# A change to a kernel

A Trainium2 kernel in raw Bass. Each change is traced through the code before it is run; then its result is given, and at the end why.

## The inputs

From the reference program:

~~~python
kernel_name = 'mk_macaron_d2_jaxref_r8_be6ae6'
~~~

The reference program's inputs, by name, type and shape:

~~~text
L0_attn_x: float32 [16, 512, 128]
L0_attn_WQ: float32 [128, 128]
L0_attn_WK: float32 [128, 128]
L0_attn_WV: float32 [128, 128]
L0_ffn_Wg: float32 [128, 8]
L0_ffn_bg: float32 [8]
L0_ffn_W1: float32 [8, 128, 512]
L0_ffn_b1: float32 [8, 512]
L0_ffn_W2: float32 [8, 512, 128]
L0_ffn_b2: float32 [8, 128]
L1_attn_W_in: float32 [512, 128]
L1_attn_conv_w1: float32 [256, 4]
L1_attn_conv_b1: float32 [256]
L1_attn_conv_w2: float32 [256, 4]
L1_attn_conv_b2: float32 [256]
L1_attn_conv_gates: float32 [2]
L1_attn_W_x: float32 [96, 256]
L1_attn_W_dt: float32 [256, 64]
L1_attn_b_dt: float32 [256]
L1_attn_A_log: float32 [256, 16]
L1_attn_D_param: float32 [256]
L1_attn_W_out: float32 [128, 256]
L1_ffn_gate_w: float32 [128, 8]
L1_ffn_w1: float32 [8, 128, 512]
L1_ffn_b1: float32 [8, 512]
L1_ffn_w2: float32 [8, 512, 128]
L1_ffn_b2: float32 [8, 128]
L1_ffn_gamma: float32 [128]
L1_ffn_beta: float32 [128]
~~~

## The kernel

This version passes the check below. Parts that the changes do not touch are left out, as marked.

~~~python
import concourse.bass as bass
from concourse import mybir
from contextlib import ExitStack
F32 = mybir.dt.float32
BF16 = mybir.dt.bfloat16
I32 = mybir.dt.int32
U32 = mybir.dt.uint32
ALU = mybir.AluOpType
ACT = mybir.ActivationFunctionType
AX = mybir.AxisListType
P = 128
BATCH, SEQ, D = 16, 512, 128
TOKENS = BATCH * SEQ
TILES = TOKENS // P
SEQ_TILES = SEQ // P
EXPERTS, TOPK, HIDDEN = 8, 2, 512
FT = HIDDEN // P
BLOCK = 256
BANK = 512
# ... lines 20 to 24 left out
ROW = D + 1 + TOPK
NOWHERE = TOPK * TOKENS
SPREAD = BLOCK // P
# ... lines 28 to 37 left out
INNER, STATES, RANK, TAPS = 256, 16, 64, 4
DT = INNER // P
PAD = 2 * (TAPS - 1)
class Chain:
    def __init__(self, eng, sem):
        self.eng, self.sem, self.n, self.base = eng, sem, 0, None
    def turn(self, i, per, turns):
        self.base, self.start, self.per, self.turns = i * per, self.n, per, turns
    def leave(self):
        assert self.n - self.start == self.per, (self.n - self.start, self.per)
        self.n = self.start + self.per * self.turns
        self.base = None
    def link(self, ins):
# ... lines 51 to 54 left out
        self.eng.wait_ge(self.sem, at if self.base is None else self.base + at)
    def __call__(self, ins):
        straight(self.link(ins))
def straight(*parts):
    for part in parts:
        for _ in part:
            pass
def then(*parts):
    for part in parts:
        yield from part
def weave(*parts):
    parts = list(parts)
    while parts:
# ... lines 68 to 73 stand in the diff
    def __init__(self, nc, name):
        self.nc, self.name, self.ctx, self.sems = nc, name, ExitStack(), []
    def sem(self, n):
        self.sems.append(self.nc.alloc_semaphore(f"{self.name}_{n}"))
        return self.sems[-1]
    def sb(self, n, shape, dtype=F32):
        return self.ctx.enter_context(self.nc.sbuf_tensor(f"{self.name}_{n}", shape, dtype))
# ... lines 81 to 94 left out
def sequences(eng, body, chain=None, links=0, steps=BATCH, tail=1):
    turns = (steps - 3 - tail) // 2
# ... lines 97 to 107 left out
class Norm:
    def __init__(self, st, k, name, double=False, tiles=SEQ_TILES, cut=None):
        self.k, self.w, self.cut = k, 2 if double else 1, cut or (lambda s: (s * tiles, tiles))
        self.asked, self.logged, self.rooted, self.begun = (st.sem(f"{name}_{n}") for n in ("asked", "logged", "rooted", "begun"))
        self.stats = st.sb(f"{name}_stats", [P, tiles, 6])
        self.scaled = st.sem(f"{name}_scaled")
        self.mean, self.odd, self.var, self.shift, self.back = (st.sb(f"{name}_{n}", [P, tiles]) for n in ("mean", "odd", "var", "shift", "back"))
        self.shifted, self.root, self.newton, self.rstd = (st.sb(f"{name}_{n}", [P, self.w, tiles]) for n in ("shifted", "root", "newton", "rstd"))
# ... lines 116 to 126 left out
        yield from chain.link(nc.vector.scalar_tensor_tensor(out=o, in0=o, scalar=0.25, in1=o, op0=ALU.mult, op1=ALU.mult))
        yield from chain.link(nc.vector.scalar_tensor_tensor(out=v, in0=v, scalar=1.0 / D, in1=o, op0=ALU.mult, op1=ALU.add))
        last = nc.vector.tensor_scalar(w[:, 0, :], v, EPS, None, ALU.add)
# ... lines 130 to 132 left out
    def act_root(self, nc, act, s):
        T = self.cut(s)[1]
        act.wait_ge(self.asked, s + 1)
        nc.scalar.activation(self.root[:, :, 0:T], self.shifted[:, :, 0:T], ACT.Ln).then_inc(self.logged, 1)
        act.wait_ge(self.logged, s + 1)
        nc.scalar.activation(self.root[:, :, 0:T], self.root[:, :, 0:T], ACT.Exp, scale=-0.5).then_inc(self.rooted, 1)
    def dve_finish(self, nc, dve, chain, s):
        T = self.cut(s)[1]
        root, newton, shifted, rstd = (v[:, :, 0:T] for v in (self.root, self.newton, self.shifted, self.rstd))
        dve.wait_ge(self.rooted, s + 1)
        yield from chain.link(nc.vector.scalar_tensor_tensor(out=newton, in0=root, scalar=-0.5, in1=root, op0=ALU.mult, op1=ALU.mult))
        yield from chain.link(nc.vector.tensor_tensor(newton, newton, shifted, ALU.mult))
        yield from chain.link(nc.vector.scalar_tensor_tensor(out=rstd, in0=newton, scalar=1.5, in1=root, op0=ALU.add, op1=ALU.mult))
# ... lines 146 to 148 left out
    def act_apply(self, nc, act, out, s):
        t0, T = self.cut(s)
        act.wait_ge(self.scaled, s + 1)
        for j in range(T):
            last = nc.scalar.activation(out[:, j, 0:D], rows_of(self.k.X, t0 + j), ACT.Identity, bias=self.shift[:, j:j + 1], scale=self.rstd[:, self.w - 1, j:j + 1])
        return last
class Router:
    def __init__(self, st, k, first, psT, psL, psP, sizes=None):
        self.k, self.first, self.psT, self.psL, self.psP = k, first, psT, psL, psP
        self.sizes, self.whole = sizes, sizes is not None
        T = self.tiles = max(sizes) if sizes else SEQ_TILES
        places = [P, 1, TILES] if sizes else [P, 2, T]
        self.norm = Norm(st, k, "r", double=not first, tiles=T, cut=self.cut)
        self.normed, self.flipped, self.turned, self.scored, self.centred = map(st.sem, ("r_normed", "r_flipped", "r_turned", "r_scored", "r_centred"))
        self.exped, self.chosen, self.placed, self.rowed, self.taken = map(st.sem, ("r_exped", "r_chosen", "r_placed", "r_rowed", "r_taken"))
        self.scattered = [st.sem(f"r_scattered{i}") for i in range(1 if self.whole else 2)]
        self.zeroed, self.tabled = st.sem("r_zeroed"), st.sem("r_tabled")
        self.xn = st.sb("r_xn", places + [ROW])
# ... lines 167 to 173 left out
        self.run = st.sb("r_run", [P, TOPK * EXPERTS])
# ... lines 175 to 193 left out
        last = n.dve_scales(nc, s)
# ... lines 195 to 208 left out
    def pe_1a(self, nc, pe, s, b):
        psT, xn = self.psT(b), self.rows(s, b)
        pe.wait_ge(self.normed, s + 1)
        for j in range(self.cut(s)[1]):
            last = nc.tensor.transpose(psT[:, j * P:(j + 1) * P], xn[:, j, 0:D], self.k.ident[:, :])
        last.then_inc(self.flipped, 1)
    def pe_1b(self, nc, pe, s, b):
        psL = self.psL(b)
        pe.wait_ge(self.turned, s + 1)
        for j in range(self.cut(s)[1]):
            last = nc.tensor.matmul(psL[:, j * EXPERTS:(j + 1) * EXPERTS], self.xnT[:, j * P:(j + 1) * P], self.k.gate_w[:, 0 if self.first else 1, :], start=True, stop=True)
        last.then_inc(self.scored, 1)
# ... lines 221 to 240 left out
    def act_2(self, nc, act, s):
        T = self.cut(s)[1]
        act.wait_ge(self.centred, s + 1)
        nc.scalar.activation(self.prob[:, 0:T, :], self.L[:, 0:T, :], ACT.Exp).then_inc(self.exped, 1)
# ... lines 245 to 283 left out
    def links(self):
        return (3, 2, 11 + 2, 3) if self.first else (3 + 1, 1, 11 + 2, 3)
    def pool_start(self, pool):
        self.last_row = pool.to_reg(DUMP - 1)
    def pool(self, pool, s, b):
        for i in range(self.copies(s)):
            self.pool_one(pool, s, b, i)
    def pool_one(self, pool, s, b, i):
        if i == 0:
            pool.wait_ge(self.rowed, s + 1)
            pool.sem_inc(self.taken, 1)
        pool.indirect_dma_start(out=self.k.xslots[:, :], out_offset=bass.IndirectOffsetOnAxis(ap=self.ids(s, b)[:, i:i + 1].bitcast(U32), axis=0),
                                in_=self.rows(s, b)[:, i // 2, :], in_offset=None, bounds_check=self.last_row, oob_is_err=False).then_inc(self.scattered[0 if self.whole else b], 16)
# ... lines 297 to 299 left out
        n1, start, length, nblk, end, before, ones = (st.sb(f"r_{n}", [P, E]) for n in names)
# ... lines 301 to 368 left out
    def __init__(self, st, k, source, tiles=SEQ_TILES, cut=None):
        self.k, self.source, self.cut = k, source, cut or (lambda s: (s * tiles, tiles))
        self.arrived = [st.sem(f"t_arrived{i}") for i in range(2)]
        self.taken, self.summed = st.sem("t_taken"), st.sem("t_summed")
        self.store = st.sb("t_rows", [P, 2, tiles, TOPK * D])
# ... lines 374 to 401 left out
STEPS = [SEQ_TILES, SEQ_TILES] + [2 * SEQ_TILES] * (TILES // SEQ_TILES // 2 - 1)
def route_stage(nc, k, name, source, first, x=None, here=(), blank=(), w=None):
    with Stage(nc, name) as st:
        st.sems.extend(here)
        psT, psL, psP = st.pb("psT", [P, 2 * SEQ_TILES * P]), st.pb("psL", [P, 2, BANK]), st.pb("psP", [P, BANK])
        R = Router(st, k, first, lambda b: psT[:, :], lambda b: psL[:, b % 2, :], lambda b: psP[:, :], STEPS)
        G = Take(st, k, source, max(STEPS), R.cut) if source is not None else None
        psG = st.pb("psG", [P, 2 * SEQ_TILES * D]) if G else None
        empty = st.sb("empty", [P, SPREAD * ROW])
        blanked, linked, cleared, loaded, gated, exped = map(st.sem, ("blanked", "linked", "cleared", "loaded", "gated", "exped"))
        if blank:
            nothing = st.sb("nothing", [P, BLOCK])
        if w:
            tap, gmax = st.sb("tap", [P, 2, TAPS, INNER]), st.sb("gmax", [P, 1])
        last = len(STEPS) - 1
        block = st.block()
        @block.vector
        def _(dve):
# ... lines 420 to 424 left out
            def stats(s):
                if G:
                    G.dve_sum(nc, dve, s, psG)
                else:
                    dve.wait_ge(here[s], 16)
                straight(R.norm.dve_stats(nc, chain, s))
# ... lines 431 to 441 left out
            if w:
                dve.wait_ge(loaded, 7 * 16)
                for c in range(2):
                    for t in range(TAPS):
                        nc.vector.tensor_tensor(k.Wtap[:, c, t, :], k.Win[:, 0:INNER], tap[:, c, t, :], ALU.mult)
                for dt in range(DT):
                    nc.vector.tensor_scalar(k.diag[:, dt, :], k.ident[:, :], k.col[:, dt, 3:4], None, ALU.mult)
                chain(nc.vector.tensor_reduce(gmax[:, :], k.gates[:, :], AX.X, ALU.max))
                nc.vector.tensor_scalar(k.gates[:, :], k.gates[:, :], gmax[:, :], None, ALU.subtract).then_inc(gated, 1)
# ... lines 451 to 457 stand in the diff
            act.preload_act_table_set("natural_log_exp_and_others")
            def head(s):
                R.norm.act_root(nc, act, s)
# ... lines 461 to 514 left out
        G = Take(st, k, source)
        linked, added, saved = st.sem("linked"), st.sem("added"), st.sem("saved")
# ... lines 517 to 539 left out
        loaded, zeroed, cleared = map(st.sem, ("loaded", "zeroed", "cleared"))
        empty = st.sb("empty", [P, SPREAD * ROW])
# ... lines 542 to 577 left out
        sem, sb, pb = st.sem, st.sb, st.pb
# ... lines 579 to 581 left out
        x_flipped, xT_ready, h_summed, h_ready, y_summed, y_biased, y_ready, weighed, g_ready, sent = map(
            sem, ("x_flipped", "xT_ready", "h_summed", "h_ready", "y_summed", "y_biased", "y_ready", "weighed", "g_ready", "sent"))
# ... lines 584 to 589 left out
        H = sb("H", [P, 2, FT, BLOCK])
        yr = sb("yr", [P, RING, SPREAD, D])
        psX = pb("psX", [P, BANK])
        psH = pb("psH", [P, FT, BANK])
        psY = pb("psY", [P, 2, BANK])
# ... lines 595 to 700 left out
def attention_stage(nc, k, wqkv, source):
    with Stage(nc, "att") as st:
        sem, sb, pb = st.sem, st.sb, st.pb
        w_ready, linked, normed, flipped, turned, q_summed, k_summed, v_summed, qk_ready, v_ready = map(
            sem, ("w_ready", "linked", "normed", "flipped", "turned", "q_summed", "k_summed", "v_summed", "qk_ready", "v_ready"))
        scored, topped, exped, p_flipped, p_turned, summed, added, holed, cleared = map(
            sem, ("scored", "topped", "exped", "p_flipped", "p_turned", "summed", "added", "holed", "cleared"))
        W = sb("W", [P, 3, P])
        xn = sb("xn", [P, 4, D])
# ... lines 710 to 713 left out
        top, ntop, total, inv = (sb(n, [P, SEQ_TILES]) for n in ("top", "ntop", "total", "inv"))
        empty = sb("empty", [P, SPREAD * ROW])
# ... lines 716 to 718 left out
        psR = pb("psR", [P, SEQ])
        G = Take(st, k, source)
        N = Norm(st, k, "n")
        R = Router(st, k, True, lambda b: psT[:, :], lambda b: psR[:, 0:4 * EXPERTS], lambda b: psR[:, 256:])
# ... lines 723 to 730 left out
        there = lambda s, d: not isinstance(s, int) or 0 <= s + d < BATCH
        positive = lambda count: not isinstance(count, int) or count > 0
# ... lines 733 to 735 left out
            def body(s, b, turn, first, last):
                if there(s, -2):
                    R.pool(pool, s - 2, b)
# ... lines 739 to 840 left out
            def normal(s):
                N.act_apply(nc, act, xn, s).then_inc(normed, 1)
# ... lines 843 to 911 left out
        def _(dve):
# ... lines 913 to 915 left out
            def stats(s, b, turn):
                yield from G.dve(nc, dve, chain, s, b, turn)
                yield from N.dve_stats(nc, chain, s)
            def normalize(s):
                yield from N.dve_finish(nc, dve, chain, s)
                N.dve_scales(nc, s).then_inc(N.scaled, 1)
# ... lines 922 to 931 left out
            def finish(s, i):
# ... lines 933 to 942 left out
            def body(s, b, turn, first, last):
                before, ahead, older = there(s, -1), there(s, 2), there(s, -2)
# ... lines 945 to 953 left out
            sequences(dve, body, chain, 2 * (3 * ST + 2 + 4 + 3 + 4 + sum(R.links())), tail=3)
            s, b = BATCH - 1, 1
            straight(finish(s, 2), R.dve_2a(nc, dve, chain, s - 1, 0), finish(s, 3))
            weave(R.dve_2b(nc, dve, chain, s - 1, 0), renormalize(s))
# ... lines 958 to 969 stand in the diff
        absv, soft = pre[:, 0:DT, :], pre[:, DT:, :]
        zs, xc, delta = (sb(n, [P, 2, DT, SEQ]) for n in ("zs", "xc", "delta"))
        low = sb("low", [RANK + 2 * STATES, SEQ])
        v, rest = sb("v", [P, DT, SEQ]), sb("rest", [P, DT, SEQ])
        RA, RH, RP = 4, 4, 4
        dA, H, HC = (sb(n, [P, r, DT, SEQ]) for n, r in (("dA", RA), ("H", RH), ("HC", RP)))
        ST, NB = SEQ_TILES, STATES
        SKIP = 9
        CHUNK, SLOTS = 2, 4
        CHUNKS = STATES // CHUNK
        BC = sb("BC", [P, SLOTS, 2, CHUNK, SEQ])
        empty = dA[:, 0, :, :].rearrange("p a t -> p (a t)")[:, 0:SPREAD * ROW]
        psA, psX, ux = pb("psA", [P, SEQ]), pb("psX", [P, DT, SEQ]), pb("ux", [P, DT, SEQ])
        psR, psY = pb("psR", [P, SEQ]), pb("psY", [P, DT, SEQ])
# ... lines 984 to 1013 stand in the diff
                sp.wait_ge(low_ready, s + 1)
                sp.dma_start(k.bc_rows[b], low[RANK:, :]).then_inc(rows_out, 16)
                sp.wait_ge(rows_out, s * 16 + 16)
                both = k.bc_rows[b].rearrange("(a k n) t -> a k n t", a=1, k=2)
                for c in range(CHUNKS):
                    if s > 0 or c >= SLOTS:
                        sp.wait_ge(hc_ready, s * NB + (c - SLOTS + 1) * CHUNK)
                    sp.dma_start(BC[:, c % SLOTS, :, :, :], both[:, :, c * CHUNK:(c + 1) * CHUNK, :].to_broadcast([P, 2, CHUNK, SEQ])).then_inc(bc_ready[c % SLOTS], 16)
                if s + 3 < BATCH:
                    G.load(sp, s + 3)
            for s in range(3):
                G.load(sp, s)
            for s in range(BATCH):
                spread(s, s % 2)
# ... lines 1028 to 1056 stand in the diff
            def steps(s, dt):
                if dt == 0:
                    pe.wait_ge(low_ready, s + 1)
# ... lines 1060 to 1157 stand in the diff
                    act.wait_ge(dt_summed, s * DT + dt + 1)
                    nc.scalar.activation(absv[:, dt, :], psA[:, :], ACT.Abs, bias=col[:, dt, 2:3]).then_inc(abs_ready, 1)
                    nc.scalar.activation(v[:, dt, :], psA[:, :], ACT.Relu, bias=col[:, dt, 2:3]).then_inc(v_half if dt == 0 else v_ready, 1)
                act.wait_ge(abs_ready, s * DT + DT)
                nc.scalar.activation(soft, absv, ACT.Exp, scale=-1.0).then_inc(u_ready, 1)
                act.wait_ge(u_ready, s + 1)
                nc.scalar.activation(rest[:, :, :], soft, ACT.Identity, bias=1.0).then_inc(one_ready, 1)
# ... lines 1165 to 1347 stand in the diff
    with ExitStack() as ctx:
        sb = lambda n, s, t=F32: ctx.enter_context(nc.sbuf_tensor(n, s, t))
        k.X = sb("X", [P, TILES, D])
        k.ident = sb("ident", [P, P])
        k.ident_bf = sb("ident_bf", [P, P], BF16)
        k.before = sb("before", [P, P], BF16)
        k.causal = sb("causal", [P, P], BF16)
        k.ones = sb("ones", [P, P], BF16)
        k.small = sb("small", [P, SMALL])
# ... lines 1357 to 1359 left out
        k.token, k.slot = sb("token", [P, TILES]), sb("slot", [P, SPREAD])
        k.pad_row = sb("pad_row", [P, EXPERTS], I32)
        k.middle = sb("middle", [P, NBLK])
# ... lines 1363 to 1368 stand in the diff
        k.xslots = nc.dram_tensor("xslots", [DUMP + BLOCK, ROW], F32, kind="Internal").ap()
        back = {n: nc.dram_tensor(f"{n}_back", [NOWHERE, D], F32, kind="Internal").ap() for n in "abcd"}
        here = [nc.alloc_semaphore(f"x_here{i}") for i in range(len(STEPS))]
# ... lines 1372 to 1382 left out
def kernel(**inputs):
# ... lines 1384 to 1420 left out
    for name, v in arrays.items():
        v = np.ascontiguousarray(v)
        given[f"in_{name}"] = v
        args.append(nc.dram_tensor(f"in_{name}", v.shape, mybir.dt.from_np(v.dtype), kind="ExternalInput").ap())
    args.append(nc.dram_tensor("out", (TOKENS, D), F32, kind="ExternalOutput").ap())
    macaron_kernel(nc, *args)
    return run(nc, [given], core_ids=[0]).results[0]["out"].reshape(BATCH, SEQ, D)
~~~

## The check

Each version is built for the chip and then run in the instruction-level simulator with its race detector on. The run must end, and the outputs must be finite and agree with the reference within bounds. A version can fail by a data race, a semaphore race, a deadlock, NaN or inf, wrong values, a read of memory that it has not written, or a refusal by the build. The simulator fills memory that was never written with NaN and refuses most reads of bytes that still belong to an earlier tile. The race detector takes semaphore waits and drains, with what follows from them, as order. Queue order serves between TensorE's matmuls and transposes, except in the row-tile case below; on another engine it does not order a compute instruction's write after an earlier compute instruction's read, whatever the distance. It also counts as data races, when nothing orders them, two engines on one PSUM bank and 32-partition quadrant, reads included; two matmuls from different row tiles of one tiling mode into one bank and quadrant; and two Pool instructions in which different Q7 cores both read or both write the same 16 partitions, the cores being counted from each operand's start partition. A wait on an engine's compute instruction covers its earlier compute instructions. Most reads of SBUF or PSUM bytes last written under another tensor's name are refused, padding included.

## Change 1, to the kernel above

~~~diff
--- before.py
+++ after.py
@@ -68,6 +68,19 @@
         for part in list(parts):
             if next(part, parts) is parts:
                 parts.remove(part)
+class Between:
+    def __init__(self):
+        self.parts = []
+    def begin(self, part):
+        if next(part, self) is not self:
+            self.parts.append(part)
+    def step(self):
+        for part in list(self.parts):
+            if next(part, self) is self:
+                self.parts.remove(part)
+    def finish(self):
+        while self.parts:
+            self.step()
 class Core:
     pass
 class Stage:
@@ -451,7 +464,9 @@
                 dve.wait_ge(exped, 2)
                 chain(nc.vector.tensor_reduce(gmax[:, :], k.gates[:, :], AX.X, ALU.add))
                 chain(nc.vector.reciprocal(gmax[:, :], gmax[:, :]))
-                nc.vector.tensor_scalar(k.gates[:, :], k.gates[:, :], gmax[:, :], None, ALU.mult)
+                chain(nc.vector.tensor_scalar(k.gates[:, :], k.gates[:, :], gmax[:, :], None, ALU.mult))
+                for c in range(2):
+                    nc.vector.tensor_scalar(k.mixer[:, c, :], k.ident[:, :], k.gates[:, c:c + 1], None, ALU.mult)
                 nc.vector.tensor_scalar(k.A[:, :, :], k.A[:, :, :], -1.0, None, ALU.mult)
         @block.scalar
         def _(act):
@@ -958,12 +973,10 @@
             weave(R.dve_2c(nc, dve, chain, s - 1, 0), R.dve_0(nc, dve, chain, s, b, s // 2))
             straight(R.dve_2a(nc, dve, chain, s, b), R.dve_2b(nc, dve, chain, s, b), R.dve_2c(nc, dve, chain, s, b))
             R.dve_tables(nc, dve, chain, st)
-CONV_STEPS = {1: 0, 2: 1, 3: 2, 4: 3, 5: 4, 6: 5}
-EMPTY_STEPS = {n + 1: g for n, g in CONV_STEPS.items()}
 def scan_stage(nc, k, source):
     with Stage(nc, "ssm") as st:
         sem, sb, pb = st.sem, st.sb, st.pb
-        Win, Wtap, Wx, Wdt, Wout, col, gates, A, diag = k.Win, k.Wtap, k.Wx, k.Wdt, k.Wout, k.col, k.gates, k.A, k.diag
+        Win, Wtap, Wx, Wdt, Wout, col, A, diag, mixer = k.Win, k.Wtap, k.Wx, k.Wdt, k.Wout, k.col, k.A, k.diag, k.mixer
         xn = sb("xn", [P, 4, D])
         hT = sb("hT", [P, PAD + SEQ])
         pre = sb("pre", [P, 2 * DT, SEQ])
@@ -984,30 +997,19 @@
         bc_ready, rows_out = [sem(f"bc_ready{i}") for i in range(SLOTS)], sem("rows_out")
         G, N = Take(st, k, source), Norm(st, k, "n")
         R = Router(st, k, False, lambda b: psR[:, :], lambda b: psR[:, 0:4 * EXPERTS], lambda b: psR[:, 256:])
-        (linked, setup, normed, flipped, turned, fronted, emptied, silu_done, halved, mixed, projected, low_ready, one_ready, dt_summed, v_ready,
-         abs_ready, u_ready, l_ready, delta_ready, ux_ready) = map(sem, "linked setup normed flipped turned fronted emptied silu_done halved mixed projected low_ready one_ready dt_summed v_ready abs_ready u_ready l_ready delta_ready ux_ready".split())
-        dA_ready, dBx_done, h_ready, hc_ready, y_summed, y_ready, out_summed, added, cleared, z_done, h_half, dBx_half, v_half = map(
-            sem, "dA_ready dBx_done h_ready hc_ready y_summed y_ready out_summed added cleared z_done h_half dBx_half v_half".split())
+        linked, setup, normed, flipped, turned, fronted, emptied, z_fronted, z_done, silu_done, mixes, mixed = map(
+            sem, "linked setup normed flipped turned fronted emptied z_fronted z_done silu_done mixes mixed".split())
+        projected, low_ready, one_ready, dt_summed, v_half, v_ready, abs_ready, u_ready, l_ready, rest_ready, sized, delta_ready, ux_ready = map(
+            sem, "projected low_ready one_ready dt_summed v_half v_ready abs_ready u_ready l_ready rest_ready sized delta_ready ux_ready".split())
+        dA_ready, dBx_half, dBx_done, h_half, h_ready, hc_ready, y_summed, y_ready, out_summed, added, cleared = map(
+            sem, "dA_ready dBx_half dBx_done h_half h_ready hc_ready y_summed y_ready out_summed added cleared".split())
         block = st.block()
-        positive = lambda count: not isinstance(count, int) or count > 0
-        there = lambda s, d: not isinstance(s, int) or 0 <= s + d < BATCH
-        def run(eng, main, between, chain=None, links=0):
-            turns = (BATCH - 6) // 2
-            def body(s, b, turn):
-                for n in range(NB):
-                    main(s, b, n)
-                    between(s, b, turn, n)
-            for s in range(3):
-                body(s, s % 2, s // 2)
-            with eng.Fori(0, turns) as i:
-                if chain is not None:
-                    chain.turn(i, links, turns)
-                body(i * 2 + 3, 1, i + 1)
-                body(i * 2 + 4, 0, i + 2)
-                if chain is not None:
-                    chain.leave()
-            for s in range(BATCH - 3, BATCH):
-                body(s, s % 2, s // 2)
+        LAST = BATCH - 1
+        there = lambda s: 0 <= s < BATCH
+        fronts = [psX[:, 0, :], psX[:, 1, :], ux[:, 0, :], ux[:, 1, :]], [psY[:, 0, :], psY[:, 1, :]]
+        def at_least(eng, signal, count):
+            if count > 0:
+                eng.wait_ge(signal, count)
         @block.sync
         def _(sp):
             def spread(s, b):
@@ -1028,29 +1030,42 @@
             R.sp_pads(nc, sp, empty, cleared)
         @block.tensor
         def _(pe):
+            def gather(s):
+                at_least(pe, delta_ready, (s - 1) * DT)
+                if s == 1:
+                    pe.wait_ge(G.taken, 1)
+                G.pe(nc, pe, s, s % 2, s // 2, psR)
             def flip(s):
                 pe.wait_ge(normed, s + 1)
-                if positive(s):
-                    pe.wait_ge(v_ready, s)
+                at_least(pe, v_ready, s)
                 for j in range(ST):
                     last = nc.tensor.transpose(psA[:, j * P:(j + 1) * P], xn[:, j, :], k.ident[:, :])
                 last.then_inc(flipped, 1)
-            def conv(s, g):
-                c, dt = g // 2, g % 2
-                if g == 0:
-                    pe.wait_ge(turned, s + 1)
-                else:
-                    pe.wait_ge(emptied, s * 6 + g)
-                if g < 2 * DT:
-                    for t in range(TAPS):
-                        back = (TAPS - 1 - t) * (c + 1)
-                        last = nc.tensor.matmul(psA[:, :], Wtap[:, c, t, dt * P:(dt + 1) * P], hT[:, PAD - back:PAD - back + SEQ], start=(t == 0), stop=(t == TAPS - 1))
-                else:
-                    last = nc.tensor.matmul(psA[:, :], Win[:, INNER + dt * P:INNER + (dt + 1) * P], hT[:, PAD:PAD + SEQ], start=True, stop=True)
+            def conv(s, g, out):
+                c, dt = g // DT, g % DT
+                pe.wait_ge(turned, s + 1)
+                if s > 0:
+                    at_least(pe, delta_ready if g == 0 else emptied, s * DT if g == 0 else s * 4 + g)
+                for t in range(TAPS):
+                    back = (TAPS - 1 - t) * (c + 1)
+                    last = nc.tensor.matmul(out, Wtap[:, c, t, dt * P:(dt + 1) * P], hT[:, PAD - back:PAD - back + SEQ], start=(t == 0), stop=(t == TAPS - 1))
                 last.then_inc(fronted, 1)
+            def conv_z(s, dt, out):
+                if s > 0:
+                    pe.wait_ge(emptied if dt == 0 else z_done, s * 4 + 4 if dt == 0 else s * DT + 1)
+                nc.tensor.matmul(out, Win[:, INNER + dt * P:INNER + (dt + 1) * P], hT[:, PAD:PAD + SEQ], start=True, stop=True).then_inc(z_fronted, 1)
+            def mix(s):
+                pe.wait_ge(silu_done, s + 1)
+                pe.wait_ge(z_done, s * DT + DT)
+                for dt, out in enumerate((psA, psR)):
+                    if dt == 1:
+                        pe.wait_ge(G.taken, min(s + 2, BATCH))
+                        at_least(pe, added, s - 1)
+                        at_least(pe, R.rowed, s - 2)
+                    nc.tensor.matmul(out[:, :], mixer[:, 0, :], pre[:, dt, :], start=True, stop=False)
+                    nc.tensor.matmul(out[:, :], mixer[:, 1, :], pre[:, DT + dt, :], start=False, stop=True).then_inc(mixes, 1)
             def project(s, b):
-                pe.wait_ge(emptied, s * 6 + 6)
-                pe.wait_ge(mixed, s + 1)
+                pe.wait_ge(mixed, s * DT + DT)
                 for dt in range(DT):
                     last = nc.tensor.matmul(psA[0:RANK + 2 * STATES, :], Wx[:, dt, :], xc[:, b, dt, :], start=(dt == 0), stop=(dt == DT - 1))
                 last.then_inc(projected, 1)
@@ -1060,98 +1075,126 @@
                 else:
                     pe.wait_ge(v_half, s + 1)
                 nc.tensor.matmul(psA[:, :], Wdt[:, dt * P:(dt + 1) * P], low[0:RANK, :], start=True, stop=True).then_inc(dt_summed, 1)
+            def sizes(s):
+                pe.wait_ge(turned, min(s + 2, BATCH))
+                pe.wait_ge(v_ready, s + 1)
+                for dt, out in enumerate((psA, psR)):
+                    if dt == 1:
+                        at_least(pe, R.centred, s - 1)
+                    nc.tensor.matmul(out[:, :], k.ident[:, :], v[:, dt, :], start=True, stop=False)
+                    if dt == 0:
+                        pe.wait_ge(rest_ready, s + 1)
+                    nc.tensor.matmul(out[:, :], k.ident[:, :], rest[:, dt, :], start=False, stop=False)
+                    if dt == 0:
+                        pe.wait_ge(l_ready, s + 1)
+                    nc.tensor.matmul(out[:, :], k.ident[:, :], absv[:, dt, :], start=False, stop=True).then_inc(sized, 1)
             def out(s):
                 pe.wait_ge(y_ready, s + 1)
-                if there(s, 3):
-                    pe.wait_ge(G.taken, s + 4)
+                pe.wait_ge(G.taken, min(s + 4, BATCH))
                 for j in range(ST):
                     for dt in range(DT):
                         last = nc.tensor.matmul(psR[:, j * P:(j + 1) * P], v[:, dt, j * P:(j + 1) * P], Wout[:, dt, :], start=(dt == 0), stop=(dt == DT - 1))
                 last.then_inc(out_summed, 1)
             def total(s, b, n):
                 pe.wait_ge(hc_ready, s * NB + n + 1)
-                if n == 0 and positive(s):
-                    pe.wait_ge(y_ready, s)
+                if n == 0:
+                    at_least(pe, y_ready, s)
                 if n == SKIP:
                     for dt in range(DT):
                         nc.tensor.matmul(psY[:, dt, :], diag[:, dt, :], xc[:, b, dt, :], start=False, stop=False)
                 for dt in range(DT):
                     last = nc.tensor.matmul(psY[:, dt, :], k.ident[:, :], HC[:, n % RP, dt, :], start=(n == 0), stop=(n == NB - 1))
                 last.then_inc(y_summed, 1)
-            def main(s, b, n):
-                if n == 0 and there(s, -1):
-                    total(s - 1, 1 - b, NB - 2)
-                    total(s - 1, 1 - b, NB - 1)
-                if n >= 2:
-                    total(s, b, n - 2)
-            def between(s, b, turn, n):
-                if there(s, -1):
-                    if n == 2:
-                        out(s - 1)
-                    if n == 7:
-                        pe.wait_ge(added, s)
-                        R.pe_1a(nc, pe, s - 1, 1 - b)
-                    if n == 9:
-                        R.pe_1b(nc, pe, s - 1, 1 - b)
-                    if n == 13:
-                        R.pe_2(nc, pe, s - 1, 1 - b)
-                if there(s, 1):
-                    if n in CONV_STEPS:
-                        conv(s + 1, CONV_STEPS[n])
-                    if n == 10:
-                        project(s + 1, 1 - b)
-                    if n == 11:
-                        steps(s + 1, 0)
-                    if n == 12:
-                        steps(s + 1, 1)
-                if there(s, 2):
-                    if n == 0:
-                        if there(s, -2):
-                            pe.wait_ge(R.rowed, s - 1)
-                        G.pe(nc, pe, s + 2, b, turn + 1, psR)
-                    if n == 15:
-                        flip(s + 2)
+            def logits(s):
+                pe.wait_ge(added, s + 1)
+                pe.wait_ge(mixed, min(s + 3, BATCH) * DT)
+                at_least(pe, R.rowed, s)
+                R.pe_1a(nc, pe, s, s % 2)
+            def places(s):
+                pe.wait_ge(added, min(s + 2, LAST))
+                R.pe_2(nc, pe, s, s % 2)
             pe.wait_ge(setup, 1)
-            G.pe(nc, pe, 0, 0, 0, psR)
+            gather(0)
             flip(0)
-            for g in range(6):
-                conv(0, g)
+            gather(1)
+            for g in range(4):
+                conv(0, g, fronts[0][g])
+            for dt in range(DT):
+                conv_z(0, dt, fronts[1][dt])
+            mix(0)
             project(0, 0)
             steps(0, 0)
             steps(0, 1)
-            G.pe(nc, pe, 1, 1, 0, psR)
             flip(1)
-            run(pe, main, between)
-            for n in range(NB - 2, NB):
-                total(BATCH - 1, 1, n)
-            out(BATCH - 1)
-            R.pe_1a(nc, pe, BATCH - 1, 1)
-            R.pe_1b(nc, pe, BATCH - 1, 1)
-            R.pe_2(nc, pe, BATCH - 1, 1)
+            sizes(0)
+            for s in range(BATCH):
+                b = s % 2
+                before, after, later, older = there(s - 1), there(s + 1), there(s + 2), there(s - 2)
+                for n in range(NB):
+                    if n == 0 and before:
+                        total(s - 1, 1 - b, NB - 2)
+                        total(s - 1, 1 - b, NB - 1)
+                    if n >= 2:
+                        total(s, b, n - 2)
+                    if n == 0 and later:
+                        gather(s + 2)
+                    if n == 2 and before:
+                        out(s - 1)
+                    if 1 <= n <= 4 and after:
+                        conv(s + 1, n - 1, psA[:, :])
+                    if n == 5 and older:
+                        places(s - 2)
+                    if n in (5, 6) and after:
+                        conv_z(s + 1, n - 5, psA[:, :])
+                    if n == 8 and after:
+                        mix(s + 1)
+                    if n == 9 and after:
+                        project(s + 1, 1 - b)
+                    if n == 10 and before:
+                        logits(s - 1)
+                    if n == 10 and after:
+                        steps(s + 1, 0)
+                    if n == 11 and after:
+                        steps(s + 1, 1)
+                    if n == 12 and before:
+                        R.pe_1b(nc, pe, s - 1, 1 - b)
+                    if n == 12 and later:
+                        flip(s + 2)
+                    if n == 14 and after:
+                        sizes(s + 1)
+            total(LAST, 1, NB - 2)
+            total(LAST, 1, NB - 1)
+            places(LAST - 1)
+            pe.wait_ge(R.rowed, LAST)
+            out(LAST)
+            logits(LAST)
+            R.pe_1b(nc, pe, LAST, 1)
+            R.pe_2(nc, pe, LAST, 1)
         @block.scalar
         def _(act):
             def to_hT(s):
                 act.wait_ge(flipped, s + 1)
                 nc.scalar.activation(hT[:, PAD:], psA[:, :], ACT.Copy).then_inc(turned, 1)
-            def empty(s, b, g):
-                c, dt = g // 2, g % 2
-                act.wait_ge(fronted, s * 6 + g + 1)
-                if g < 4:
-                    nc.scalar.activation(pre[:, g, :], psA[:, :], ACT.Identity, bias=col[:, dt, c:c + 1]).then_inc(emptied, 1)
-                else:
-                    nc.scalar.activation(zs[:, b, dt, :], psA[:, :], ACT.Copy).then_inc(emptied, 1)
-            def silu(s, b):
+            def empty(s, g, front):
+                act.wait_ge(fronted, s * 4 + g + 1)
+                nc.scalar.activation(pre[:, g, :], front, ACT.Identity, bias=col[:, g % DT, g // DT:g // DT + 1]).then_inc(emptied, 1)
+            def silu(s, b, front):
                 act.preload_act_table_set("silu_and_others")
-                act.wait_ge(emptied, s * 6 + 6)
+                act.wait_ge(z_fronted, s * DT + 1)
+                at_least(act, y_ready, s - 1)
+                nc.scalar.activation(zs[:, b, 0, :], front[0], ACT.Silu).then_inc(z_done, 1)
+                act.wait_ge(emptied, s * 4 + 4)
                 nc.scalar.activation(pre[:, :, :], pre[:, :, :], ACT.Silu).then_inc(silu_done, 1)
-                nc.scalar.activation(zs[:, b, :, :], zs[:, b, :, :], ACT.Silu).then_inc(z_done, 1)
+                act.wait_ge(z_fronted, s * DT + 2)
+                nc.scalar.activation(zs[:, b, 1, :], front[1], ACT.Silu).then_inc(z_done, 1)
                 act.preload_act_table_set("natural_log_exp_and_others")
-                act.wait_ge(silu_done, s + 1)
-                nc.scalar.activation(xc[:, b, :, :], pre[:, 0:DT, :], ACT.Identity, scale=gates[:, 0:1]).then_inc(halved, 1)
+            def to_xc(s, b):
+                for dt, front in enumerate((psA, psR)):
+                    act.wait_ge(mixes, s * DT + dt + 1)
+                    nc.scalar.activation(xc[:, b, dt, :], front[:, :], ACT.Copy).then_inc(mixed, 1)
             def to_low(s):
                 act.wait_ge(projected, s + 1)
-                if positive(s):
-                    act.wait_ge(rows_out, s * 16)
+                at_least(act, rows_out, s * 16)
                 nc.scalar.activation(low[:, :], psA[0:RANK + 2 * STATES, :], ACT.Copy).then_inc(low_ready, 1)
             def soften(s):
                 for dt in range(DT):
@@ -1165,183 +1208,180 @@
                 act.preload_act_table_set("natural_log")
                 nc.scalar.activation(absv, soft, ACT.Ln, bias=1.0).then_inc(l_ready, 1)
                 act.preload_act_table_set("natural_log_exp_and_others")
+            def to_delta(s, b):
+                for dt, front in enumerate((psA, psR)):
+                    act.wait_ge(sized, s * DT + dt + 1)
+                    nc.scalar.activation(delta[:, b, dt, :], front[:, :], ACT.Copy).then_inc(delta_ready, 1)
             def decay(s, b, n):
                 if n == 0:
-                    act.wait_ge(delta_ready, s + 1)
-                if positive(s * NB + n - RA + 1):
-                    act.wait_ge(h_ready, s * NB + n - RA + 1)
+                    act.wait_ge(delta_ready, s * DT + DT)
+                at_least(act, h_ready, s * NB + n - RA + 1)
                 for dt in range(DT):
                     last = nc.scalar.activation(dA[:, n % RA, dt, 1:], delta[:, b, dt, 1:], ACT.Exp, scale=A[:, dt, n:n + 1])
                 last.then_inc(dA_ready, 1)
-            def main(s, b, n):
-                if n + 2 < NB:
-                    decay(s, b, n + 2)
-                elif there(s, 1):
-                    decay(s + 1, 1 - b, n + 2 - NB)
-            def between(s, b, turn, n):
-                if there(s, -1):
-                    if n == 4:
-                        R.norm.act_root(nc, act, s - 1)
-                    if n == 6:
-                        R.act_0(nc, act, s - 1, 1 - b, turn - 1 + b)
-                    if n == 8:
-                        R.act_1(nc, act, s - 1, 1 - b)
-                    if n == 10:
-                        R.act_2(nc, act, s - 1)
-                if there(s, 1):
-                    if n in EMPTY_STEPS:
-                        empty(s + 1, 1 - b, EMPTY_STEPS[n])
-                    if n == 0:
-                        to_hT(s + 1)
-                    if n == 7 and there(s, 2):
-                        N.act_root(nc, act, s + 2)
-                    if n == 8:
-                        silu(s + 1, 1 - b)
-                    if n == 11:
-                        to_low(s + 1)
-                    if n == 12:
-                        soften(s + 1)
-                if there(s, 2):
-                    if n == 11:
-                        N.act_apply(nc, act, xn, s + 2).then_inc(normed, 1)
+            def normal(s):
+                N.act_apply(nc, act, xn, s).then_inc(normed, 1)
             act.preload_act_table_set("natural_log_exp_and_others")
             act.wait_ge(setup, 1)
             N.act_root(nc, act, 0)
-            N.act_apply(nc, act, xn, 0).then_inc(normed, 1)
+            normal(0)
             to_hT(0)
-            for g in range(6):
-                empty(0, 0, g)
-            silu(0, 0)
+            for g in range(4):
+                empty(0, g, fronts[0][g])
+            silu(0, 0, fronts[1])
+            to_xc(0, 0)
             to_low(0)
+            N.act_root(nc, act, 1)
+            normal(1)
             soften(0)
-            N.act_root(nc, act, 1)
-            N.act_apply(nc, act, xn, 1).then_inc(normed, 1)
+            to_hT(1)
+            to_delta(0, 0)
             decay(0, 0, 0)
             decay(0, 0, 1)
-            run(act, main, between)
-            R.norm.act_root(nc, act, BATCH - 1)
-            R.act_0(nc, act, BATCH - 1, 1, (BATCH - 1) // 2)
-            R.act_1(nc, act, BATCH - 1, 1)
-            R.act_2(nc, act, BATCH - 1)
+            for s in range(BATCH):
+                b = s % 2
+                before, after, later = there(s - 1), there(s + 1), there(s + 2)
+                for n in range(NB):
+                    if n + 2 < NB:
+                        decay(s, b, n + 2)
+                    elif after:
+                        if n + 2 == NB:
+                            to_delta(s + 1, 1 - b)
+                        decay(s + 1, 1 - b, n + 2 - NB)
+                    if 2 <= n <= 5 and after:
+                        empty(s + 1, n - 2, psA[:, :])
+                    if n == 5 and later:
+                        N.act_root(nc, act, s + 2)
+                    if n == 6 and before:
+                        R.norm.act_root(nc, act, s - 1)
+                    if n == 6 and after:
+                        silu(s + 1, 1 - b, (psA[:, :], psA[:, :]))
+                    if n == 8 and after:
+                        to_xc(s + 1, 1 - b)
+                    if n == 9 and after:
+                        to_low(s + 1)
+                    if n == 9 and before:
+                        R.act_0(nc, act, s - 1, 1 - b, (s - 1) // 2)
+                    if n == 10 and before:
+                        R.act_1(nc, act, s - 1, 1 - b)
+                    if n == 10 and later:
+                        normal(s + 2)
+                    if n == 11 and after:
+                        soften(s + 1)
+                    if n == 13 and before:
+                        R.act_2(nc, act, s - 1)
+                    if n == 13 and later:
+                        to_hT(s + 2)
+            R.norm.act_root(nc, act, LAST)
+            R.act_0(nc, act, LAST, 1, LAST // 2)
+            R.act_1(nc, act, LAST, 1)
+            R.act_2(nc, act, LAST)
         @block.gpsimd
         def _(pool):
-            def main(s, b, n):
-                pool.wait_ge(h_ready, s * NB + n + 1)
-                if n + 1 < NB or there(s, 1):
-                    pool.wait_ge(dBx_half, s * NB + n + 2)
-                if positive(s * NB + n - RP + 1):
-                    pool.wait_ge(y_summed, s * NB + n - RP + 1)
-                nc.gpsimd.tensor_tensor(HC[:, n % RP, :, :], H[:, n % RH, :, :], BC[:, n // CHUNK % SLOTS, 1, n % CHUNK:n % CHUNK + 1, :].to_broadcast([P, DT, SEQ]), ALU.mult).then_inc(hc_ready, 1)
-            def between(s, b, turn, n):
-                if n < 8 and there(s, -2):
-                    R.pool_one(pool, s - 2, b, n)
             R.pool_start(pool)
-            run(pool, main, between)
-            R.pool(pool, BATCH - 2, 0)
-            R.pool(pool, BATCH - 1, 1)
+            for s in range(BATCH):
+                for n in range(NB):
+                    pool.wait_ge(h_ready, s * NB + n + 1)
+                    if s < LAST or n + 1 < NB:
+                        pool.wait_ge(dBx_done, s * NB + n + 2)
+                    at_least(pool, y_summed, s * NB + n - RP + 1)
+                    nc.gpsimd.tensor_tensor(HC[:, n % RP, :, :], H[:, n % RH, :, :], BC[:, n // CHUNK % SLOTS, 1, n % CHUNK:n % CHUNK + 1, :].to_broadcast([P, DT, SEQ]), ALU.mult).then_inc(hc_ready, 1)
+                    if n >= 8 and there(s - 2):
+                        R.pool_one(pool, s - 2, s % 2, n - 8)
+            R.pool(pool, LAST - 1, 0)
+            R.pool(pool, LAST, 1)
         @block.vector
         def _(dve):
             chain = Chain(dve, linked)
-            def stats(s, b, turn):
+            small = Between()
+            def take(s):
                 G.dve_sum(nc, dve, s, psR)
-                straight(N.dve_stats(nc, chain, s))
             def normalize(s):
-                straight(N.dve_finish(nc, dve, chain, s))
+                yield from N.dve_finish(nc, dve, chain, s)
                 N.dve_scales(nc, s).then_inc(N.scaled, 1)
-            def mix(s, b):
-                dve.wait_ge(halved, s + 1)
-                nc.vector.scalar_tensor_tensor(out=xc[:, b, :, :], in0=pre[:, 2:4, :], scalar=gates[:, 1:2], in1=xc[:, b, :, :],
-                                               op0=ALU.mult, op1=ALU.add).then_inc(mixed, 1)
-            def step_sizes_1(s, b):
+            def correct(s):
                 dve.wait_ge(one_ready, s + 1)
-                chain(nc.vector.scalar_tensor_tensor(out=rest[:, :, :], in0=rest[:, :, :], scalar=-1.0, in1=soft, op0=ALU.add, op1=ALU.subtract))
-            def step_sizes_2(s, b):
-                dve.wait_ge(l_ready, s + 1)
-                chain(nc.vector.tensor_tensor(rest[:, :, :], absv, rest[:, :, :], ALU.subtract))
-                nc.vector.tensor_tensor(delta[:, b, :, :], rest[:, :, :], v[:, :, :], ALU.add).then_inc(delta_ready, 1)
-                dve.wait_ge(delta_ready, s + 1)
-                if positive(s):
-                    dve.wait_ge(dBx_done, s * NB)
+                nc.vector.scalar_tensor_tensor(out=rest[:, :, :], in0=rest[:, :, :], scalar=-1.0, in1=soft, op0=ALU.add, op1=ALU.subtract, reverse1=True).then_inc(rest_ready, 1)
+            def weigh(s, b):
+                dve.wait_ge(delta_ready, s * DT + DT)
+                at_least(dve, dBx_done, s * NB)
                 nc.vector.tensor_tensor(ux[:, :, :], delta[:, b, :, :], xc[:, b, :, :], ALU.mult).then_inc(ux_ready, 1)
             def gated(s, b):
                 dve.wait_ge(y_summed, s * NB + NB)
-                dve.wait_ge(z_done, s + 1)
+                dve.wait_ge(z_done, s * DT + DT)
                 nc.vector.tensor_tensor(v[:, :, :], psY[:, :, :], zs[:, b, :, :], ALU.mult).then_inc(y_ready, 1)
             def add(s):
                 dve.wait_ge(out_summed, s + 1)
                 four = k.X[:, bass.ds(s * ST, ST), :]
                 nc.vector.tensor_tensor(four, four, psR[:, :].rearrange("p (a d) -> p a d", a=ST), ALU.add).then_inc(added, 1)
-            def main(s, b, n):
+                dve.wait_ge(added, s + 1)
+            def state(s, n):
+                m = s * NB + n
                 if n == 0:
                     dve.wait_ge(ux_ready, s + 1)
                 c = n // CHUNK
                 if n % CHUNK == 0:
                     dve.wait_ge(bc_ready[c % SLOTS], (s * (CHUNKS // SLOTS) + c // SLOTS + 1) * 16)
-                if positive(s * NB + n):
-                    dve.wait_ge(h_half, s * NB + n)
+                at_least(dve, h_half, m)
                 nc.vector.tensor_tensor(psX[:, 0, :], ux[:, 0, :], BC[:, c % SLOTS, 0, n % CHUNK, :], ALU.mult).then_inc(dBx_half, 1)
-                if positive(s * NB + n):
-                    dve.wait_ge(h_ready, s * NB + n)
+                small.step()
+                at_least(dve, h_ready, m)
                 nc.vector.tensor_tensor(psX[:, 1, :], ux[:, 1, :], BC[:, c % SLOTS, 0, n % CHUNK, :], ALU.mult).then_inc(dBx_done, 1)
-                dve.wait_ge(dBx_half, s * NB + n + 1)
-                dve.wait_ge(dA_ready, s * NB + n + 1)
-                if positive(s * NB + n - RH + 1):
-                    dve.wait_ge(hc_ready, s * NB + n - RH + 1)
+                small.step()
+                dve.wait_ge(dBx_half, m + 1)
+                dve.wait_ge(dA_ready, m + 1)
+                at_least(dve, hc_ready, m - RH + 1)
                 nc.vector.tensor_tensor_scan(H[:, n % RH, 0, :], dA[:, n % RA, 0, :], psX[:, 0, :], 0.0, ALU.mult, ALU.add).then_inc(h_half, 1)
-                dve.wait_ge(dBx_done, s * NB + n + 1)
+                dve.wait_ge(dBx_done, m + 1)
                 nc.vector.tensor_tensor_scan(H[:, n % RH, 1, :], dA[:, n % RA, 1, :], psX[:, 1, :], 0.0, ALU.mult, ALU.add).then_inc(h_ready, 1)
-            def between(s, b, turn, n):
-                if there(s, -1):
-                    if n == 1:
-                        gated(s - 1, 1 - b)
-                    if n == 3:
-                        add(s - 1)
-                        dve.wait_ge(added, s)
-                        straight(R.norm.dve_stats(nc, chain, s - 1))
-                    if n == 5:
-                        straight(R.dve_0(nc, dve, chain, s - 1, 1 - b, turn - 1 + b))
-                    if n == 10:
-                        straight(R.dve_2a(nc, dve, chain, s - 1, 1 - b))
-                    if n == 12:
-                        straight(R.dve_2b(nc, dve, chain, s - 1, 1 - b))
-                    if n == 14:
-                        straight(R.dve_2c(nc, dve, chain, s - 1, 1 - b))
-                if there(s, 1):
-                    if n == 10:
-                        mix(s + 1, 1 - b)
-                    if n == 14:
-                        step_sizes_1(s + 1, 1 - b)
-                    if n == 15:
-                        step_sizes_2(s + 1, 1 - b)
-                if there(s, 2):
-                    if n == 2:
-                        stats(s + 2, b, turn + 1)
-                    if n == 9:
-                        normalize(s + 2)
             nc.vector.memset(hT[:, 0:PAD], 0.0)
             for r in range(RA):
                 nc.vector.memset(dA[:, r, :, 0:1], 0.0)
             R.dve_start(nc).then_inc(setup, 1)
             dve.wait_ge(setup, 1)
-            stats(0, 0, 0)
-            normalize(0)
-            mix(0, 0)
-            step_sizes_1(0, 0)
-            step_sizes_2(0, 0)
-            stats(1, 1, 0)
-            normalize(1)
-            links = 4 + 3 + 4 + sum(R.links()) + 2
-            run(dve, main, between, chain, 2 * links)
-            s, b = BATCH - 1, 1
-            gated(s, b)
-            add(s)
-            dve.wait_ge(added, BATCH)
+            take(0)
+            straight(N.dve_stats(nc, chain, 0), normalize(0))
+            take(1)
+            straight(N.dve_stats(nc, chain, 1), normalize(1))
+            correct(0)
+            weigh(0, 0)
+            for s in range(BATCH):
+                b = s % 2
+                before, after, later, older = there(s - 1), there(s + 1), there(s + 2), there(s - 2)
+                for n in range(NB):
+                    state(s, n)
+                    if n == 1 and before:
+                        gated(s - 1, 1 - b)
+                    if n == 2 and later:
+                        take(s + 2)
+                        small.begin(N.dve_stats(nc, chain, s + 2))
+                    if n == 3 and before:
+                        add(s - 1)
+                        small.begin(R.norm.dve_stats(nc, chain, s - 1))
+                    if n == 5 and later:
+                        small.begin(normalize(s + 2))
+                    if n == 5 and older:
+                        small.begin(R.dve_2c(nc, dve, chain, s - 2, b))
+                    if n == 6 and before:
+                        small.begin(R.dve_0(nc, dve, chain, s - 1, 1 - b, (s - 1) // 2))
+                    if n == 12 and before:
+                        small.begin(R.dve_2a(nc, dve, chain, s - 1, 1 - b))
+                    if n == 13 and after:
+                        correct(s + 1)
+                    if n == 13 and before:
+                        small.begin(R.dve_2b(nc, dve, chain, s - 1, 1 - b))
+                    if n == 15 and after:
+                        weigh(s + 1, 1 - b)
+            small.finish()
+            gated(LAST, 1)
+            straight(R.dve_2c(nc, dve, chain, LAST - 1, 0))
+            add(LAST)
             clear_rows(nc, empty).then_inc(cleared, 1)
-            straight(R.norm.dve_stats(nc, chain, s))
-            straight(R.dve_0(nc, dve, chain, s, b, s // 2))
-            straight(R.dve_2a(nc, dve, chain, s, b))
-            straight(R.dve_2b(nc, dve, chain, s, b))
-            straight(R.dve_2c(nc, dve, chain, s, b))
+            straight(R.norm.dve_stats(nc, chain, LAST))
+            straight(R.dve_0(nc, dve, chain, LAST, 1, LAST // 2))
+            straight(R.dve_2a(nc, dve, chain, LAST, 1))
+            straight(R.dve_2b(nc, dve, chain, LAST, 1))
+            straight(R.dve_2c(nc, dve, chain, LAST, 1))
             R.dve_tables(nc, dve, chain, st)
 def macaron_kernel(nc, x, consts, l0_pack, l1_pack, l0_b2, l1_b2, wqkv, l0_bg, l0_wg, l1_wg, gamma, beta, w_in, taps, w_x, w_dt, w_out, col, conv_gates, out):
     k = Core()
@@ -1363,6 +1403,7 @@
         k.block_row = sb("block_row", [P, NBLK], I32)
         k.owner = sb("owner", [P, NBLK], I32)
         k.Win, k.Wtap, k.diag = sb("Win", [P, 2 * INNER]), sb("Wtap", [P, 2, TAPS, INNER]), sb("diag", [P, DT, P])
+        k.mixer = sb("mixer", [P, 2, P])
         k.Wx, k.Wdt, k.Wout = sb("Wx", [P, DT, RANK + 2 * STATES]), sb("Wdt", [RANK, INNER]), sb("Wout", [P, DT, D])
         k.col, k.gates, k.A = sb("col", [P, DT, 4 + STATES]), sb("gates", [P, 2]), sb("A", [P, DT, STATES])
         k.bc_rows = nc.dram_tensor("bc_rows", [2, 2 * STATES, SEQ], F32, kind="Internal").ap()
~~~

### Trace

1. Hunks in order.
 - Class `Between`: holds generators; `begin`, `step` and `finish` advance them.
 - Route stage: `k.gates` is chained, and `k.mixer[:, c, :]` = ident × gate c is added.
 - Scan setup: four semaphores added and `halved` dropped; `fronts` lays the prologue over psX, ux and psY.
 - PE: new `gather`, `conv`, `conv_z`, `mix`, `sizes`, `logits`, `places`; all 16 steps unrolled.
 - ACT: `to_xc` and `to_delta` evacuate psA/psR; `silu` reads z from PSUM.
 - Pool: `dBx_done` replaces `dBx_half`; scatters move to n = 8..15.
 - DVE: small work goes through `small`; `correct` uses `reverse1=True`; `mix`, one subtract and one add are gone.
 - New SBUF tensor `mixer` [P,2,128] fp32, 1 KiB per partition.

2. Mixer. The gates product is now inside `chain(...)`, which waits on its own increment before the two `tensor_scalar` reads of `k.gates[:, c:c+1]`. `k.ident` is already read there for `k.diag`. The mixer is read in the later stage, as diag is; the stage's exit lines are left out. PSUM stays at psA 1, psX 2, ux 2, psR 1, psY 2 = 8 banks.

3. Arithmetic. Before: delta = v + (L − ((rest−1) − soft)). Now `correct` with `reverse1` gives soft − (rest−1), and `sizes` sums v + rest + absv by identity matmuls, with start only on the first and stop on the third. The value is the same. `mix` gives g0·pre[dt] + g1·pre[DT+dt], as before. Each group opens and closes before its bank is reused. The Trainium skill does not say how the builder names reversed operands, so the keyword is a small build risk.

4. Prologue. Four convs write psX0, psX1, ux0, ux1 and two z matmuls write psY0, psY1: six distinct banks, so no wait between them is needed beyond `turned` ≥ 1. `mix(0)` waits z_done 2 and silu_done 1, then G.taken min(2,16) = 2 before psR. DVE reaches `take(1)` after `normalize(0)`, which needs only rooted 1, so that is met. `weigh(0,0)` overwrites ux after delta_ready 2, an ACT increment later than all the empties; that also covers psX for the first `state`.

5. Does prologue ACT/DVE/PE order lock? ACT runs to_low(0), act_root(1), normal(1), soften(0), to_hT(1), to_delta(0). PE runs steps(0,0), steps(0,1), flip(1), sizes(0). DVE runs stats(1), normalize(1), correct(0), weigh(0). flip(1) needs normed 2 and v_ready 1; sizes(0) needs turned 2, rest_ready 1, l_ready 1. Each awaited item precedes its waiter in that chain, so it ends.

6. psA in a middle trip, s = 5. conv(6,0) waits delta_ready 12 (to_delta(5) issued 10 and then 12 counts two per step, 6·2). conv(6,g) waits emptied 24+g; conv_z waits emptied 28, then z_done 13. mix(6) waits z_done 14; project waits mixed 14; steps wait low_ready 7 and v_half 7. flip(7) waits v_ready 7; sizes(6) waits turned 8. Every writer follows the ACT reader of the previous content. For s = 14 no flip exists, yet sizes(15) waits turned 16 and v_ready 16.

7. psR, s = 5. gather(7) waits delta_ready 12, after to_delta(5) read psR. out(4) waits taken 8. places(3) waits added min(5,15) = 5. mix(6) waits taken 8, added 5, rowed 4 (rows of step 3). logits(4) waits added 5, mixed 14, rowed 4. pe_1b(4) waits turned inside R. sizes(6) waits centred 5. That closes the cycle. In trip 15 no gather exists; out(14) waits y_ready 15, which DVE raises after weigh(15) waited delta_ready 32, so to_delta(15) is covered.

8. pre, v, rest, delta reuse. empty(s+1) overwrites pre after fronted, raised by PE behind sizes(s), which itself waited rest_ready and l_ready; the DVE read of soft is therefore covered. gated(s−1) overwrites v after DVE waited delta_ready of step s, hence after sizes(s). soften(s+1) overwrites v after dt_summed, behind out(s−1) on PE. to_delta(s+1) rewrites the buffer of s−1, long ordered through sized and the state chain. zs[b] is rewritten after y_ready s−1. No removed wait is missed here.

9. Could `begin(normalize)` at n = 5 block on rooted before its stats have been emitted? The old constant counts 4 links for stats. Begun at n = 2: link 1; state 3 gives links 2, 3; state 4 gives link 4 and the end. Router stats begun at n = 3 end in state 5, before dve_0 at n = 6. dve_2a has one link and ends in state 13 before 2b begins.

10. dve_2b has 13 links by `links()`, order assumed from the tuple: begin 1, states 14 and 15 reach 5, states 0 to 3 reach 13, state 4 ends it. So `chosen` is emitted before dve_2c begins at n = 5, where PE's places(s−2) also stands. Its three links then end in states 6 and 7, before PE's mix at n = 8 and Pool's first scatter need rowed.

11. Deadlock at n = 8: ACT has issued decay(10) when `to_xc` blocks, PE has issued total(6). DVE can go on to state 10, more than 2c needs. At n = 12 dve_2a wants scored; PE needs total(10), hence hc index 10, dBx_done of state 11: already issued. At n = 13 `correct` wants one_ready from ACT n = 11, and 2b wants exped from ACT n = 13, whose decay(15) needs h index 11. Both are reachable.

12. Pool waits dBx_done for n+1; DVE's state n+1 does not depend on HC n before that. The last slot, s = 15, n = 15, skips the wait. pool_one covers i = 0..7 for n = 8..15.

13. Tail. `small.finish()` ends 2b(14); gated(15), then 2c(14) waits placed from places(14), whose added 15 is met. PE waits rowed 15, then out(15), logits(15) with added 16, mixed 32. DVE add(15) follows. No cycle.

14. Operands: ux×BC, psY×zs, X+psR and the scans each have one PSUM input; Pool touches only SBUF. The unprinted Router bodies remain, but attention already weaves 2c with dve_0 and 2b with renormalize.

15. No fault is found in printed lines. The riskiest new access is `mix` writing psR on top of router places, closed by `at_least(pe, R.rowed, s - 2)`. The remaining risk is the unseen Router waits and `reverse1`. The forecast is a pass.

Verdict before the run: it passes the check (chance of passing: 77 in 100).

### Result

The version passed the check. It also gave the right result on a Trainium2 chip.

## Why change 1 passed

A near version deadlocked:

~~~text
DeadlockException: Deadlock detected!
simulate(): machine quiescent with 43 timeline(s) still parked — deadlock:
  core 0 I-10219: parked on SemWait { wait: SyncWait { sync_type: semaphore, id: 146, ant_name: Some("ssm_low_ready"), wait_mode: sem_ge_imm, wait_value: Some(2), wait_reg: None }, receive_overhead_ns: 0 }
  core 0 I-10772: parked on SemWait { wait: SyncWait { sync_type: semaphore, id: 167, ant_name: Some("ssm_added"), wait_mode: sem_ge_imm, wait_value: Some(1), wait_reg: None }, receive_overhead_ns: 29 }
[cut]
~~~

From that version to this one:

~~~diff
--- before.py
+++ after.py
@@ -1061,6 +1061,6 @@
                     if dt == 1:
                         pe.wait_ge(G.taken, min(s + 2, BATCH))
-                        at_least(pe, added, s)
-                        at_least(pe, R.rowed, s - 1)
+                        at_least(pe, added, s - 1)
+                        at_least(pe, R.rowed, s - 2)
                     nc.tensor.matmul(out[:, :], mixer[:, 0, :], pre[:, dt, :], start=True, stop=False)
                     nc.tensor.matmul(out[:, :], mixer[:, 1, :], pre[:, DT + dt, :], start=False, stop=True).then_inc(mixes, 1)
@@ -1081,5 +1081,5 @@
                 for dt, out in enumerate((psA, psR)):
                     if dt == 1:
-                        at_least(pe, R.centred, s)
+                        at_least(pe, R.centred, s - 1)
                     nc.tensor.matmul(out[:, :], k.ident[:, :], v[:, dt, :], start=True, stop=False)
                     if dt == 0:
@@ -1108,9 +1108,9 @@
             def logits(s):
                 pe.wait_ge(added, s + 1)
-                at_least(pe, mixed, min(s + 2, BATCH) * DT)
+                pe.wait_ge(mixed, min(s + 3, BATCH) * DT)
                 at_least(pe, R.rowed, s)
                 R.pe_1a(nc, pe, s, s % 2)
             def places(s):
-                at_least(pe, added, min(s + 2, BATCH))
+                pe.wait_ge(added, min(s + 2, LAST))
                 R.pe_2(nc, pe, s, s % 2)
             pe.wait_ge(setup, 1)
~~~

The place most likely to break is psR on TensorE. `mix(s + 1)` at n = 8 of trip s overwrites it, so it must wait for readers of the previous contents, yet only for DVE work that is issued without that matmul. In trip 0, `mix(1)` here waits `at_least(pe, added, s - 1)`, a count of 0, so no wait is emitted. In trip s the count is s, which `add(s - 1)` at n = 3 reaches.

The near version asked `at_least(pe, added, s)`. In trip 0 that is 1, but `add(0)` is issued only in trip 1 at n = 3, behind work that needs `mix(1)`. The message fits this: I-10772 is parked on `ssm_added` for 1. It names no engine, but the other printed waits for 1, in `add(0)` and `logits(0)`, come only in trip 1. I-10219, parked on `ssm_low_ready` for 2, is likely SP's `spread(1)`: `project(1)` stands after `mix(1)` on TensorE.

Three other near lines would have hung later (not run; which Router part raises which semaphore is read from names and call order, since those bodies are left out). `mix(2)` in trip 1 asked `rowed` 1, which `dve_2c(0)` gives only in trip 2. `sizes(1)` asked `centred` 1, which `dve_2a(0)` gives only in trip 1. Tail `places(14)` asked `added` 16, while DVE issues `add(15)` after `dve_2c(14)`, which needs that places result; `min(s + 2, LAST)` asks 15.

The deciding rule, that a wait must not need an increment issued behind its own dependents, comes from the code, and the message confirms it.

The trace in hindsight. Step 7 decided it: its middle trip has `mix(6)` on `added` 5 and `rowed` 4, and `sizes(6)` on `centred` 5, all produced within trip 5. Step 13 adds the tail, `places(14)` on `added` 15. Step 6 holds one false remark: "to_delta(5) issued 10 and then 12"; its two increments bring `delta_ready` to 11 and 12. The wait of 12 there is right. Steps 9 and 10 rest on the left-out body of `link` and the left-out Router bodies. The pass settles step 15's doubts on `reverse1` and the unseen Router waits for this build and run; the chip run also gave the right result.

To carry over. When a software-pipelined stage shares one PSUM bank among several steps, evaluate each guard's count in the first trip and the tail, and check that the engine raising it issues that increment before anything that depends on the guarded matmul.
